# A change to a kernel

A Trainium2 kernel in raw Bass for eight cores. Each change is traced through the code before it is run; then its result is given, and at the end why.

## The inputs

The reference program's inputs, by name, type and shape, before any split over the cores:

~~~text
L0_attn_tokens: float32 [16, 2048, 1024]
L0_attn_norm_w: float32 [1024]
L0_attn_W_in: float32 [256, 1024]
L0_attn_b_in: float32 [256]
L0_attn_W_out: float32 [1024, 256]
L0_attn_b_out: float32 [1024]
L0_attn_W_skip: float32 [1024, 1024]
L0_attn_b_skip: float32 [1024]
L0_attn_log_decay: float32 [256]
L0_ffn_w1: float32 [4096, 1024]
L0_ffn_conv_w: float32 [4096, 1, 3]
L0_ffn_conv_b: float32 [4096]
L0_ffn_w2: float32 [1024, 4096]
L1_attn_wq: float32 [1024, 1024]
L1_attn_wk: float32 [1024, 1024]
L1_attn_wv: float32 [1024, 1024]
L1_attn_wo: float32 [1024, 1024]
L1_ffn_U1: float32 [1024, 256]
L1_ffn_V1: float32 [256, 4096]
L1_ffn_b1: float32 [4096]
L1_ffn_U2: float32 [4096, 256]
L1_ffn_V2: float32 [256, 1024]
L1_ffn_b2: float32 [1024]
~~~

## The kernel

This version passes the check below. Parts that the changes do not touch are left out, as marked.

~~~python
import contextlib
import numpy as np
import concourse.bass as bass
import concourse.mybir as mybir
from concourse.bass_utils import run_bass_kernel_spmd
F32 = mybir.dt.float32
BF16 = mybir.dt.bfloat16
F16 = mybir.dt.float16
FP8 = mybir.dt.float8e4
I16 = mybir.dt.int16
AF = mybir.ActivationFunctionType
ALU = mybir.AluOpType
AX = mybir.AxisListType
NCORE = 8
B, S, D = 16, 2048, 1024
BPC = B // NCORE
TOK = BPC * S
NT = TOK // 128
# ... lines 19 to 25 stand in the diff
        self.sem, self.n = sem, 0
    def step(self):
        self.n += 1
        return self.sem, 1
    def last(self):
        return self.sem, self.n
class Signals:
    def __init__(self, nc, stk):
        def sem(name):
            return stk.enter_context(nc.semaphore(name))
        def sems(name, n):
            return [sem("%s%d" % (name, i)) for i in range(n)]
        self.own_v, self.own_g = sem("own_v"), sem("own_g")
        self.con_v, self.con_s, self.con_g = sem("con_v"), sem("con_s"), sem("con_g")
        self.ld_const, self.ld_win, self.ld_wout = sem("ld_const"), sem("ld_win"), sem("ld_wout")
        self.ld_wsk = sems("ld_wsk", 2)
        self.ld_low, self.ld_up, self.ld_rank = sem("ld_low"), sem("ld_up"), sem("ld_rank")
        self.ld_conv, self.ld_edge, self.ld_mask = sem("ld_conv"), sem("ld_edge"), sem("ld_mask")
        self.xio = sems("xio", XT)
        self.tile_io = sems("tile_io", 8)
        self.w_load = sems("w_load", 8)
        self.v_out, self.c_out = sems("v_out", 2), sems("c_out", 2)
        self.v_in = sems("v_in", 6)
        self.w_read, self.w_done = sem("w_read"), sem("w_done")
        self.w_acc, self.w_tot, self.w_mean = sem("w_acc"), sem("w_tot"), sem("w_mean")
        self.x_aggr, self.x_small, self.x_norm = sem("x_aggr"), sem("x_small"), sem("x_norm")
        self.x_turn, self.x_take = sem("x_turn"), sem("x_take")
        self.y_mm, self.y_pre, self.y_ln = sem("y_mm"), sem("y_pre"), sem("y_ln")
        self.y_small, self.y_scaled, self.y_done = sem("y_small"), sem("y_scaled"), sem("y_done")
        self.a_up, self.a_u, self.a_scan = sem("a_up"), sem("a_u"), sem("a_scan")
        self.a_sb, self.a_skip = sem("a_sb"), sem("a_skip")
        self.q_mean, self.q_cen, self.q_max = sem("q_mean"), sem("q_cen"), sem("q_max")
        self.q_scale, self.q_z, self.q_int = sem("q_scale"), sem("q_z"), sem("q_int")
        self.q_turn, self.q_take = sem("q_turn"), sem("q_take")
        self.c_up, self.c_mid, self.c_tap = sem("c_up"), sem("c_mid"), sem("c_tap")
        self.c_silu, self.c_edge, self.c_ext = sem("c_silu"), sem("c_edge"), sem("c_ext")
        self.c_fold, self.c_maxT, self.c_qmax = sem("c_fold"), sem("c_maxT"), sem("c_qmax")
        self.c_rep, self.c_s2, self.c_qs = sem("c_rep"), sem("c_s2"), sem("c_qs")
        self.c_u, self.c_r, self.c_int = sem("c_u"), sem("c_r"), sem("c_int")
        self.c_down, self.c_pst, self.c_pv = sem("c_down"), sem("c_pst"), sem("c_pv")
        self.c_tl, self.c_res = sem("c_tl"), sem("c_res")
        self.e_v, self.e_g, self.e_s, self.e_p = sem("e_v"), sem("e_g"), sem("e_s"), sem("e_p")
        self.b_sel, self.b_scl, self.b_pp = sem("b_sel"), sem("b_scl"), sem("b_pp")
        self.b_ev_v, self.b_ev_s, self.b_vev = sem("b_ev_v"), sem("b_ev_s"), sem("b_vev")
        self.b_S, self.b_nb, self.b_exp = sem("b_S"), sem("b_nb"), sem("b_exp")
        self.b_flip, self.b_prA, self.b_prV = sem("b_flip"), sem("b_prA"), sem("b_prV")
        self.b_av, self.b_cx = sem("b_av"), sem("b_cx")
        self.o_max, self.o_ss, self.o_small = sem("o_max"), sem("o_ss"), sem("o_small")
        self.o_z, self.o_int, self.o_turn = sem("o_z"), sem("o_int"), sem("o_turn")
        self.o_take, self.o_mm, self.o_cl = sem("o_take"), sem("o_mm"), sem("o_cl")
        self.o_pm, self.o_tl, self.o_x3 = sem("o_pm"), sem("o_tl"), sem("o_x3")
        self.f_p, self.f_pT, self.f_h = sem("f_p"), sem("f_pT"), sem("f_h")
        self.f_hs, self.f_q, self.f_qv, self.f_qs = sem("f_hs"), sem("f_q"), sem("f_qv"), sem("f_qs")
class Dram:
    def __init__(self, nc):
        def ext(name, shape):
            return nc.dram_tensor(name, shape, F32, kind="ExternalInput").ap()
        self.x = ext("x", [TOK, 1024])
        self.y = nc.dram_tensor("y", [TOK, 1024], F32, kind="ExternalOutput").ap()
        self.x1 = nc.dram_tensor("x1", [TOK, 1024], F32, kind="Internal").ap()
        self.x2 = nc.dram_tensor("x2", [TOK, 1024], F32, kind="Internal").ap()
# ... lines 87 to 109 left out
class Memory:
# ... lines 111 to 121 left out
    def common(self, stk):
        def sb(name, shape, dt):
            return stk.enter_context(self.nc.sbuf_tensor(name, shape, dt))
        self.ident = sb("ident", [128, 128], BF16)
        self.identf = sb("identf", [128, 128], F32)
        self.idh = sb("idh", [128, 128], F16)
        self.ones = sb("ones", [128, 128], F32)
        self.cmagic = sb("cmagic", [128, 1], F32)
        self.expo = sb("expo", [128, 2, 4], F32)
        self.w1 = sb("c_w1", [128, 8, 4096], FP8)
        self.f_mwc = sb("c_mwc", [128, 2], F32)
        self.f_rs = sb("c_rscale", [128, 2], F32)
        self.f_acc = [sb("c_acc%d" % i, [128, 33], F32) for i in range(2)]
        self.t_mwc = sb("b_mwc", [128, 4], F32)
        self.t_rs = sb("b_rscale", [128, 4], F32)
        self.t_acc = [sb("b_acc%d" % i, [128, 33], F32) for i in range(4)]
        flat = self.w1[:].rearrange("p c f -> p (c f)")
        self.tern = {nm: flat[:, 8192 * i:8192 * (i + 1)].rearrange("p (c e) -> p c e", e=1024)
                     for i, nm in enumerate("oqkv")}
        self.spare = flat[:, 8192:32768]
        self.h2a = sb("c_h2a", [128, 32, 512], BF16)
        self.cxs = [sb("c_xs%d" % i, [128, 1024], F32) for i in range(4)]
        self.cbst = [sb("c_bst%d" % i, [128, 2, 6], F32) for i in range(4)]
        self.cmv = [sb("c_mv%d" % i, [128, 4, 2], F32) for i in range(2)]
        self.csm = [sb("c_sm%d" % i, [128, 8, 4], F32) for i in range(2)]
        self.cw = sb("c_cw", [128, 3, 32], F32)
        self.cb = sb("c_cb", [128, 32], F32)
        area = self.h2a[:].rearrange("p c t -> p (c t)").bitcast(F32)
        self.bxs = [area[:, 4096 * i:4096 * (i + 1)].rearrange("p (s d) -> p s d", s=4)
                    for i in range(2)]
        self.bbst = sb("b_bst", [128, 4, 2, 6], F32)
        self.bmv = [sb("b_mv%d" % i, [128, 4, 2], F32) for i in range(2)]
        self.bsm = [sb("b_sm%d" % i, [128, 12, 4], F32) for i in range(2)]
        self.cqk = sb("b_cqk", [128, 1], F32)
        self.ocs = [self.bxs[i // 4][:, i % 4, :] for i in range(8)]
        self.osm = [sb("o_sm%d" % i, [128, 9, 4], F32) for i in range(3)]
        self.scl0 = sb("b_scl0", [128, 2, 64], F32)
        self.edge = sb("c_edge", [128, 32, 16], BF16)
        self.qeT = sb("c_qeT", [128, 8, 48], BF16)
        area = self.qeT[:].rearrange("p c t -> p (c t)").bitcast(F32)
        self.sel = area[:, 0:128].rearrange("p (h a) -> p h a", a=8)
        self.og = area[:, 128:144]
        area = self.edge[:].rearrange("p c e -> p (c e)")
        self.ogs = area[:, 0:128].bitcast(F32).rearrange("p (s g) -> p s g", g=16)
        self.msk = area[0:8, 256:512].rearrange("p (n h a) -> p n h a", n=2, a=8)
    def scan(self, stk):
        def sb(name, shape, dt):
            return stk.enter_context(self.nc.sbuf_tensor(name, shape, dt))
        def ps(name, shape, dt):
            return stk.enter_context(self.nc.psum_tensor(name, shape, dt))
        self.win = sb("a_win", [128, 8, 256], BF16)
        self.wsk = sb("a_wsk", [128, 8, 1024], BF16)
        self.wout = sb("a_wout", [128, 2, 1024], BF16)
        self.normw = sb("a_normw", [128, 8], F32)
        self.b_in = sb("a_bin", [128, 2], F32)
        self.decay = sb("a_decay", [128, 2, 512], F32)
        self.dec_c = sb("a_decc", [128, 4], F32)
        self.b3 = sb("a_b3", [96, 1024], BF16)
        self.ones3 = sb("a_ones3", [96, 128], BF16)
        self.st_in = sb("a_stin", [128, 8, 256], F32)
        self.st_sk = self.w1[:].rearrange("p c f -> p (c f)").bitcast(F32).rearrange(
            "p (c e) -> p c e", e=1024)
        more = [sb("a_wst%d" % i, [128, 1024], F32) for i in range(2)]
        self.a_scr = [sb("a_scr%d" % i, [128, 1024], BF16)[:] for i in range(2)]
# ... lines 186 to 192 stand in the diff
                     for i in range(2)]
        scan = area[:, 8192:16384].bitcast(F32).rearrange("p (n i t) -> p n i t", n=4, i=2)
        self.us = [scan[:, i] for i in range(2)]
        self.ss = [scan[:, 2 + i] for i in range(2)]
        self.sbf = [sb("a_sbf%d" % i, [128, 2, 512], BF16) for i in range(2)]
        self.tt = [sb("a_tt%d" % i, [128, 1024], F32) for i in range(3)]
        self.abst = [sb("a_bst%d" % i, [128, 2, 6], F32) for i in range(4)]
        self.apv = [sb("a_pv%d" % i, [128, 8], F32) for i in range(12)]
        self.apo = [sb("a_po%d" % i, [128, 5], F32) for i in range(3)]
        self.psU = [ps("a_psU%d" % i, [128, 512], F32) for i in range(2)]
        self.apsT = [ps("a_psT%d" % i, [128, 8, 128], BF16) for i in range(2)]
        self.psY = [ps("a_psY%d" % i, [128, 1024], F32) for i in range(2)]
    def ffn(self, stk):
        def sb(name, shape, dt):
            return stk.enter_context(self.nc.sbuf_tensor(name, shape, dt))
        def ps(name, shape, dt):
            return stk.enter_context(self.nc.psum_tensor(name, shape, dt))
        self.w2 = sb("c_w2", [128, 32, 1024], FP8)
        self.czt = sb("c_zt", [128, 1024], F16)
        self.cxq = sb("c_xq", [128, 1024], BF16)
        cxqT0 = sb("c_xqT0", [128, 8, 512], BF16)
        self.cv = [sb("c_cv%d" % i, [128, 512], F32) for i in range(4)]
        self.mxb = sb("c_mxb", [128, 2, 512], BF16)
        self.mnb = sb("c_mnb", [128, 2, 512], BF16)
        self.cxqT = [cxqT0, sb("c_xqT1", [128, 8, 512], BF16)]
        self.h2 = [self.h2a, sb("c_h2b", [128, 32, 512], BF16)]
        self.uf = [sb("c_uf%d" % i, [128, 4, 128], F32) for i in range(4)]
        ur = sb("c_ur", [128, 2, 4, 128], F16)
        self.ur = [ur[:, i] for i in range(2)]
        self.s2rep = sb("c_s2rep", [128, 512], F32)
        self.cxr = [sb("c_xr%d" % i, [128, 1024], F32) for i in range(2)]
        self.ctl = sb("c_tl", [128, 1024], F32)
        self.qs = [sb("c_qs%d" % i, [128, 5, 4], F32) for i in range(3)]
        self.cpv = [sb("c_pv%d" % i, [128, 6], F32) for i in range(2)]
        self.ste = sb("c_ste", [48, 2, 6], F32)
        self.ve = sb("c_ve", [48, 9], F32)
        self.psH = [ps("c_psH%d" % i, [128, 512], F32) for i in range(2)]
        self.psX = ps("c_psX", [128, 8, 128], BF16)
        self.psR = ps("c_psR", [128, 512], F32)
        self.psO = [ps("c_psO%d" % i, [128, 1024], F32) for i in range(2)]
        spare = self.h2[1][:].rearrange("p c t -> p (c t)")
        self.w2_ring = [spare.bitcast(F32)[:, 1024 * i:1024 * (i + 1)] for i in range(8)]
        self.w2_scr = [ur[:].rearrange("p n c t -> p (n c t)").bitcast(BF16), self.s2rep[:].bitcast(BF16)]
        self.xe = self.cxr[1][0:48]
        self.ze = self.uf[0][0:48].rearrange("p c t -> p (c t)").bitcast(F16)
        self.qe = self.uf[1][0:48].rearrange("p c t -> p (c t)").bitcast(BF16)
        self.he = self.uf[2][:].rearrange("p c t -> p (c t)")[:, 0:384].rearrange(
            "p (c e k) -> p c e k", c=8, k=3)
        self.hs = [self.uf[3][:].rearrange("p c t -> p (c t)")[:, 128 * i:128 * (i + 1)].rearrange(
            "p (c e) -> p c e", c=8) for i in range(2)]
        self.t_ring = [b[:] for b in self.cxs] + [
            self.cxqT[b][:].rearrange("p c t -> p (c t)").bitcast(F32)[:, 1024 * n:1024 * (n + 1)]
            for b in range(2) for n in range(2)]
        self.t_scr = [self.czt[:].bitcast(BF16), self.cxq[:]]
    def attention(self, stk):
        def sb(name, shape, dt):
            return stk.enter_context(self.nc.sbuf_tensor(name, shape, dt))
        def ps(name, shape, dt):
            return stk.enter_context(self.nc.psum_tensor(name, shape, dt))
        qg0 = sb("b_qg0", [72, 4, 16, 128], BF16)
        kg0 = sb("b_kg0", [72, 4, 16, 128], BF16)
# ... lines 254 to 281 left out
    def tail(self, stk):
        def sb(name, shape, dt):
            return stk.enter_context(self.nc.sbuf_tensor(name, shape, dt))
# ... lines 285 to 292 left out
        self.fxs = self.cxs + [sb("f_xs%d" % i, [128, 1024], F32) for i in range(4, XT)]
# ... lines 294 to 313 left out
def x_loaded(n):
    return 32 * (n // XR) + 16
def x_stored(n):
    return 32 * (n // XR) + 32
def fx_base(slot):
    return 32 * len(range(slot, NT, XR)) if slot < XR else 0
# ... lines 320 to 359 left out
               s.reads + len(s.steps), s.rounds)
    return a, c, s, r
W_SCAN, W_FFN, W_SUM, W_RND = streams()
def load_piece(E, m, s, p, ring, src, j, first=()):
    _, w, n = p.steps[j]
    old = j - p.slots
    if old < 0:
        for sem, value in first:
            E.wait_ge(sem, value)
    elif p.steps[old][0] == "sum":
        E.wait_ge(s.w_read, p.read(old))
    else:
        E.wait_ge(s.w_done, p.round_no[old])
    E.dma_start(out=ring[j % p.slots], in_=src[w][n]).then_inc(s.w_load[j % p.slots], 16)
def read_piece(E, m, s, p, ring, scr, acc, rs, mean, j):
    kind, w, n = p.steps[j]
    st = ring[j % p.slots]
    E.wait_ge(s.w_load[j % p.slots], p.loaded(j))
    if kind == "sum":
        E.activation(scr[j % 2], st, AF.Abs, accum_out=acc[w][:, n:n + 1])._wait_ge(
            s.w_read, max(p.read(j - 2), 0)).then_inc(s.w_read, 1)
    else:
        E.activation(integers(st), st, AF.Identity, scale=rs[:, w:w + 1])._wait_ge(
            s.w_mean, mean[w]).then_inc(s.w_read, 1)
def integers(st):
    return st.bitcast(I16)[:, 0:1024]
def settle_piece(E, m, s, p, ring, dst, j):
    kind, w, n = p.steps[j]
    if kind != "round":
        return
    E.tensor_scalar(dst(w, n), integers(ring[j % p.slots]), 1.0, -1.0, ALU.min, ALU.max, saturate=False)._wait_ge(
        s.w_read, p.read(j)).then_inc(s.w_done, 1)
def mean_sums(E, s, p, acc, n, no, w):
    E.reduce_sum(acc[:, 32:33], acc[:, 0:n], axis=AX.X)._wait_ge(
        s.w_read, p.last_read(w)).then_inc(s.w_acc, 1)
def mean_total(E, m, s, out, acc, no):
    E.wait_ge(s.w_acc, no)
    E.matmul(out[:, 0:1], m.ones[:], acc[:, 32:33], start=True, stop=True).then_inc(s.w_tot, 1)
def mean_close(E, s, own, total, mwc, rs, n, no):
    E.tensor_scalar(mwc, total[:, 0:1], 1.0 / (131072 * n), 1e-5, ALU.mult, ALU.max)._wait_ge(
        s.w_tot, no).then_inc(*own.step())
    E.reciprocal(rs, mwc)._wait_ge(*own.last()).then_inc(s.w_mean, 1)
F_MEAN = (1, 2)
T_MEAN = (3, 4, 5, 6)
CQK = 7
def scan_steps(n):
    return [c for c in range(5 * n // 2, 5 * (n + 1) // 2) if c < len(W_SCAN.steps) + W_SCAN.lag]
def scan_sync(E, m, s, d):
    x_t, src = tiles(d.x), w_sources(d)
    wsk_r = d.w_skip_t.rearrange("(c p) e -> p c e", p=128)
    ring_first = {0: [(s.con_g, 2)], 1: [(s.con_g, 2)], 2: [(s.con_v, 3)], 3: [(s.con_v, 3)]}
    def fetch(n):
        if n >= XR:
            E.wait_ge(s.xio[n % XR], x_stored(n - XR))
        E.dma_start(out=m.axs[n % XR][:], in_=x_t[n]).then_inc(s.xio[n % XR], 16)
    for n in range(4):
        fetch(n)
    E.dma_start(out=m.st_in[:], in_=d.w_in_t.rearrange("(c p) n -> p c n", p=128)).then_inc(
        s.ld_win, 16)
    for j in range(2):
        E.dma_start(out=m.st_sk[:, 4 * j:4 * j + 4, :], in_=wsk_r[:, 4 * j:4 * j + 4, :]).then_inc(
# ... lines 421 to 437 stand in the diff
                for j in range(W_SCAN.slots):
                    load_piece(E, m, s, W_SCAN, m.a_ring, src, j, ring_first.get(j, ()))
            j = c - W_SCAN.lag + W_SCAN.slots
            if W_SCAN.slots <= j < len(W_SCAN.steps):
                load_piece(E, m, s, W_SCAN, m.a_ring, src, j)
def w_sources(d):
    return [[d.w1_t[128 * (n // 4):128 * (n // 4 + 1), 1024 * (n % 4):1024 * (n % 4 + 1)]
             for n in range(32)],
            [d.w2_t[128 * n:128 * (n + 1), :] for n in range(32)]]
def scan_scalar(E, m, s, d):
    y_t = tiles(d.x1)
    for dst, src in ((m.normw[:], d.norm_w[:]), (m.b_in[:], d.b_in[:]),
                     (m.tt[0][0:1, :], d.b_out[:]), (m.tt[1][0:1, :], d.b_skip[:]),
                     (m.dec_c[:, 0:2], d.log_decay[:])):
        E.dma_start(out=dst, in_=src).then_inc(s.ld_const, 16)
    E.activation(m.dec_c[:, 2:4], m.dec_c[:, 0:2], AF.Sigmoid)._wait_ge(s.ld_const, 80).then_inc(
        s.con_s, 1)
    def norm(n):
        v = m.apv[n % 12]
        if n >= 2:
            E.wait_ge(s.x_turn, n - 1)
        E.activation(m.axr[n % 2][:], m.axs[n % XR][:], AF.Identity, bias=v[:, 6:7],
                     scale=v[:, 4:5])._wait_ge(s.x_small, n + 1).then_inc(s.x_norm, 1)
    def project(k):
        for i in range(2):
            E.activation(m.us[k % 2][:, i, :], m.psU[i][:], AF.Identity,
                         bias=m.b_in[:, i:i + 1])._wait_ge(s.a_up, 2 * k + i + 1).then_inc(s.a_u, 1)
    def states(k):
        if k >= 2:
            E.wait_ge(s.y_mm, 4 * (k - 2) + 4)
        for i in range(2):
            E.copy(m.sbf[k % 2][:, i, :], m.ss[k % 2][:, i, :])._wait_ge(
                s.a_scan, 2 * k + i + 1).then_inc(s.a_sb, 1)
    def rescale(n):
        o, y = m.apo[n % 3], m.tt[n % 3]
        E.activation(y[:], y[:], AF.Identity, bias=o[:, 4:5], scale=o[:, 3:4])._wait_ge(
            s.y_small, n + 1).then_inc(s.y_scaled, 1)
    def put(n):
        E.wait_ge(s.y_done, n + 1)
        E.dma_start(out=y_t[n], in_=m.axs[n % XR][:]).then_inc(s.xio[n % XR], 16)
    for n in range(4):
        norm(n)
    project(0)
    for c in range(1, 8, 2):
        ins = E.activation(m.wsk[:, c, :], m.st_sk[:, c, :], AF.Identity,
                           scale=m.normw[:, c:c + 1])._wait_ge(s.ld_wsk[c // 4], 16)
        if c == 7:
            ins.then_inc(s.con_s, 1)
    states(0)
# ... lines 487 to 492 stand in the diff
            if c < len(W_SCAN.steps):
# ... lines 494 to 501 stand in the diff
            states(n // 4 + 1)
def scan_vector(E, m, s, own):
    for buf, value in ((m.ones, 1.0), (m.cmagic, MAGIC)):
        E.memset(buf[:], value)
    E.memset(m.expo[:, 0], -0.5)
    E.memset(m.expo[:, 1], -1.0)
    E.memset(m.identf[:], 1.0).then_inc(s.con_v, 1)
    E.tensor_copy(m.idh[:], m.identf[:])._wait_ge(s.con_g, 1)
    E.tensor_copy(m.ident[:], m.identf[:]).then_inc(s.con_v, 1)
    E.memset(m.ones3[:], 1.0)
    E.memset(m.b3[:], 0.0).then_inc(*own.step())
    cleared = own.last()
    def stats(n):
        bs, v, x = m.abst[n % 2], m.apv[n % 12], m.axs[n % XR]
        if n >= 2:
            E.wait_ge(s.x_aggr, n - 1)
        E.bn_stats(bs[:, 0, :], x[:, 0:512])._wait_ge(s.xio[n % XR], x_loaded(n))
        E.bn_stats(bs[:, 1, :], x[:, 512:1024]).then_inc(*own.step())
        E.bn_aggr(v[:, 0:2], bs[:])._wait_ge(*own.last()).then_inc(s.x_aggr, 1)
    def take(n):
        k, t = n // 4, n % 4
        if k >= 2:
            E.wait_ge(s.a_skip, 4 * (k - 2) + 4)
        E.tensor_copy(m.axrT[k % 2][:, :, 128 * t:128 * (t + 1)], m.apsT[n % 2][:])._wait_ge(
            s.x_turn, n + 1).then_inc(s.x_take, 1)
    def project(k):
        for i in range(2):
            init = 0.0 if k % 4 == 0 else m.ss[(k - 1) % 2][:, i, 511:512]
            if k >= 2:
                E.wait_ge(s.a_sb, 2 * (k - 2) + i + 1)
            if k:
                E.wait_ge(s.a_scan, 2 * (k - 1) + i + 1)
            else:
                E.wait_ge(s.con_g, 3)
            E.tensor_tensor_scan(m.ss[k % 2][:, i, :], m.decay[:, i, :], m.us[k % 2][:, i, :], init,
                                 ALU.mult, ALU.add)._wait_ge(s.a_u, 2 * k + i + 1).then_inc(s.a_scan, 1)
    def join(n):
        v, o, x, y, bs = m.apv[n % 12], m.apo[n % 3], m.axs[n % XR], m.tt[n % 3], m.abst[2 + n % 2]
        if n >= 3:
            E.wait_ge(s.y_done, n - 2)
        E.wait_ge(s.y_mm, n + 1)
        E.scalar_tensor_tensor(y[:, 0:512], x[:, 0:512], v[:, 5:6], m.psY[n % 2][:, 0:512],
                               ALU.mult, ALU.add)
        E.scalar_tensor_tensor(y[:, 512:1024], x[:, 512:1024], v[:, 5:6], m.psY[n % 2][:, 512:1024],
                               ALU.mult, ALU.add).then_inc(s.y_pre, 1)
        E.bn_stats(bs[:, 0, :], y[:, 0:512])._wait_ge(s.y_pre, n + 1)
        E.bn_stats(bs[:, 1, :], y[:, 512:1024]).then_inc(*own.step())
        E.bn_aggr(o[:, 0:2], bs[:])._wait_ge(*own.last()).then_inc(s.y_ln, 1)
    def biases():
        total, rest = m.tt[0][0:1, :], m.tt[2][0:1, :]
        E.wait_ge(*cleared)
        E.tensor_tensor(total, total, m.tt[1][0:1, :], ALU.add)._wait_ge(
            s.ld_const, 80).then_inc(*own.step())
        for row in (0, 32, 64):
            ins = E.tensor_copy(m.b3[row:row + 1, :], total)._wait_ge(*own.last())
            if row < 64:
                ins.then_inc(*own.step())
                E.tensor_copy(rest, m.b3[row:row + 1, :])._wait_ge(*own.last()).then_inc(*own.step())
                E.tensor_tensor(total, total, rest, ALU.subtract)._wait_ge(
                    *own.last()).then_inc(*own.step())
    for n in range(4):
        stats(n)
    for n in range(4):
        take(n)
    biases()
    for c in range(0, 8, 2):
        E.tensor_scalar(m.wsk[:, c, :], m.st_sk[:, c, :], m.normw[:, c:c + 1], None,
                        ALU.mult)._wait_ge(s.ld_wsk[c // 4], 16)
    for i in range(2):
        ins = E.tensor_copy(m.wout[:, i, :], m.st_out[:, i, :])._wait_ge(s.ld_wout, 16)
        if i == 1:
            ins.then_inc(s.con_v, 1)
# ... lines 574 to 586 stand in the diff
            join(n)
        if n + 1 < NT and n % 4 == 3:
            project(n // 4 + 1)
        for c in scan_steps(n):
            if c >= W_SCAN.lag:
                settle_piece(E, m, s, W_SCAN, m.a_ring, w1_piece(m), c - W_SCAN.lag)
        if n >= 29:
            for i in range(2 * n - 58, 2 * n - 56):
                measure_vector(E, m, s, own, i, 0)
def w1_piece(m):
    return lambda w, n: m.w1[:, n // 4, 1024 * (n % 4):1024 * (n % 4 + 1)]
def scan_tensor(E, m, s):
    def turn(n):
        if n >= 2:
            E.wait_ge(s.x_take, n - 1)
        E.wait_ge(s.x_norm, n + 1)
        for c in range(8):
            ins = E.transpose(m.apsT[n % 2][:, c, :], m.axr[n % 2][:, 128 * c:128 * (c + 1)], m.ident[:])
        ins.then_inc(s.x_turn, 1)
    def project(k):
        E.wait_ge(s.x_take, 4 * k + 4)
        for i in range(2):
            if k:
                E.wait_ge(s.a_u, 2 * (k - 1) + i + 1)
            for c in range(8):
                ins = E.matmul(m.psU[i][:], m.win[:, c, 128 * i:128 * (i + 1)], m.axrT[k % 2][:, c, :],
                               start=(c == 0), stop=(c == 7))
            ins.then_inc(s.a_up, 1)
    def skip(n):
        k, t = n // 4, n % 4
        if n >= 2:
            E.wait_ge(s.y_pre, n - 1)
        for half in range(2):
            cols = slice(512 * half, 512 * (half + 1))
            E.matmul(m.psY[n % 2][:, cols], m.ones3[:], m.b3[:, cols], start=True, stop=False)
            E.wait_ge(s.x_take, 4 * k + 4)
            for c in range(8):
                ins = E.matmul(m.psY[n % 2][:, cols], m.axrT[k % 2][:, c, 128 * t:128 * (t + 1)],
                               m.wsk[:, c, cols], start=False, stop=False)
        ins.then_inc(s.a_skip, 1)
    def outer(n):
        k, t = n // 4, n % 4
        for half in range(2):
            cols = slice(512 * half, 512 * (half + 1))
            for i in range(2):
                E.wait_ge(s.a_sb, 2 * k + i + 1)
                ins = E.matmul(m.psY[n % 2][:, cols], m.sbf[k % 2][:, i, 128 * t:128 * (t + 1)],
                               m.wout[:, i, cols], start=False, stop=(i == 1))
        ins.then_inc(s.y_mm, 1)
    E.wait_ge(s.con_v, 2)
    for n in range(4):
        turn(n)
    E.wait_ge(s.con_g, 2)
    project(0)
    E.wait_ge(s.con_v, 3)
    E.wait_ge(s.con_s, 2)
    skip(0)
    turn(4)
    for n in range(NT + 4):
        if n == 14:
            E.wait_ge(s.a_u, 7)
            mean_total(E, m, s, m.psU[0], m.f_acc[0], 1)
        if n + 5 < NT:
            turn(n + 5)
        if n < NT:
            outer(n)
        if n + 1 < NT:
            skip(n + 1)
        if n + 2 < NT and n % 4 == 2:
            if n == 14:
                E.wait_ge(s.w_mean, 1)
            project(n // 4 + 1)
def scan_gpsimd(E, m, s, own):
    E.affine_select(m.identf[:], m.identf[:], [[-1, 128]], ALU.is_equal, 0.0, base=0,
                    channel_multiplier=1)._wait_ge(s.con_v, 1).then_inc(s.con_g, 1)
    E.memset(m.decay[:], 1.0)
    def small(n):
        v = m.apv[n % 12]
        E.tensor_scalar(v[:, 2:3], v[:, 1:2], 1.0 + 1e-4, 1e-9, ALU.mult, ALU.add)._wait_ge(
            s.x_aggr, n + 1)
        E.tensor_scalar(v[:, 3:4], v[:, 1:2], 1e-5, None, ALU.add).then_inc(*own.step())
        E.tensor_tensor(v[:, 4:6], v[:, 2:4], m.expo[:, 0, 0:2], ALU.pow)._wait_ge(
            *own.last()).then_inc(*own.step())
        E.tensor_scalar(v[:, 6:7], v[:, 0:1], -1.0, v[:, 4:5], ALU.mult, ALU.mult)._wait_ge(
            *own.last()).then_inc(s.x_small, 1)
    def finish(n):
        o = m.apo[n % 3]
        E.tensor_scalar(o[:, 2:3], o[:, 1:2], 1e-5, None, ALU.add)._wait_ge(
            s.y_ln, n + 1).then_inc(*own.step())
        E.tensor_tensor(o[:, 3:4], o[:, 2:3], m.expo[:, 0, 0:1], ALU.pow)._wait_ge(
            *own.last()).then_inc(*own.step())
        E.tensor_scalar(o[:, 4:5], o[:, 0:1], -1.0, o[:, 3:4], ALU.mult, ALU.mult)._wait_ge(
            *own.last()).then_inc(s.y_small, 1)
    def leave(n):
        x, y = m.axs[n % XR], m.tt[n % 3]
        E.tensor_tensor(x[:], y[:], x[:], ALU.add)._wait_ge(s.y_scaled, n + 1).then_inc(s.y_done, 1)
    for n in range(4):
        small(n)
    E.wait_ge(s.ld_const, 80)
    for c in range(8):
        if c == 0:
            E.wait_ge(s.ld_win, 16)
        ins = E.tensor_scalar(m.win[:, c, :], m.st_in[:, c, :], m.normw[:, c:c + 1], 1.0, ALU.mult,
                              ALU.mult)
    ins.then_inc(s.con_g, 1)
    E.wait_ge(s.con_s, 1)
    for i in range(2):
# ... lines 694 to 704 stand in the diff
            finish(n)
        if n >= 29:
            for i in range(2 * n - 58, 2 * n - 56):
                measure_gpsimd(E, m, s, own, i, 0)
def measure_vector(E, m, s, own, i, k):
    mv, sm = m.cmv[k % 2], m.csm[k % 2]
    if i in (0, 2, 4, 6):
        t = i // 2
        n = 4 * k + t
        x, bs = m.cxs[n % 4], m.cbst[n % 2]
        if n >= 2:
            E.wait_ge(s.q_mean, n - 1)
        E.bn_stats(bs[:, 0, :], x[:, 0:512])._wait_ge(s.tile_io[n % 4], 16 * k + 16)
        E.bn_stats(bs[:, 1, :], x[:, 512:1024]).then_inc(*own.step())
        if k >= 2:
            E.wait_ge(s.q_scale, k - 1)
        E.bn_aggr(mv[:, t, :], bs[:])._wait_ge(*own.last()).then_inc(s.q_mean, 1)
    if i in (3, 5, 7, 9):
        t = (i - 3) // 2
        n = 4 * k + t
        E.reduce_max(sm[:, 0, t:t + 1], m.cxs[n % 4][:], axis=AX.X,
                     apply_absolute_value=True)._wait_ge(s.q_cen, n + 1).then_inc(s.q_max, 1)
def measure_gpsimd(E, m, s, own, i, k):
    mv, sm = m.cmv[k % 2], m.csm[k % 2]
    if i in (1, 3, 5, 7):
        t = i // 2
        n = 4 * k + t
        x = m.cxs[n % 4]
        E.tensor_scalar(x[:], x[:], -1.0, mv[:, t, 0:1], ALU.mult, ALU.add)._wait_ge(
            s.q_mean, n + 1).then_inc(s.q_cen, 1)
    if i == 11:
        am, ve, rs, a, a7, rc, iv, _ = (sm[:, j, :] for j in range(8))
        if k >= 2:
            E.wait_ge(s.q_int, 4 * (k - 2) + 4)
        E.tensor_scalar(ve, mv[:, :, 1], 1e-5, None, ALU.add)._wait_ge(
            s.q_max, 4 * k + 4).then_inc(*own.step())
        E.tensor_tensor(rs, ve, m.expo[:, 0, :], ALU.pow)._wait_ge(*own.last()).then_inc(*own.step())
        E.tensor_tensor(a, am, rs, ALU.mult)._wait_ge(*own.last()).then_inc(*own.step())
        E.tensor_scalar(a7, a, 1e-5, 1.0 / 127.0, ALU.max, ALU.mult)._wait_ge(
            *own.last()).then_inc(*own.step())
        E.tensor_tensor(rc, a7, m.expo[:, 1, :], ALU.pow)._wait_ge(*own.last()).then_inc(*own.step())
        E.tensor_tensor(iv, rc, rs, ALU.mult)._wait_ge(*own.last()).then_inc(*own.step())
        E.tensor_scalar(iv, iv, -1.0, None, ALU.mult)._wait_ge(*own.last()).then_inc(s.q_scale, 1)
SLOTS = [(k, i) for k in range(NW + 2) for i in range(32)]
ROUNDING = {}
for _n in range(32):
    ROUNDING.setdefault(4 + _n // 2 if _n < 8 else _n, []).append(_n)
EDGE_AT = {}
for _c in range(0, 32, 4):
    EDGE_AT.setdefault(max(_c + 1, 4 * (_c // 8) + 16), []).append(_c)
EXT_AT = {_g + 17: (_g,) for _g in range(15)}
def rounded(k, i):
    return [32 * (k - 1) + n for n in ROUNDING.get(i, ())] if 0 <= k - 1 < NW else []
def before(k, i):
    return (k, i - 1) if i else (k - 1, 31)
def ended(k, i, d):
    g = 32 * k + i - d - 47
    return g // 8 if g >= 0 and g % 8 == 0 and g // 8 < NT else None
def down_piece(k, i):
    g = 32 * (k - 1) + i - 8
    return g if 0 <= g < 32 * NW else None
def w2_places(k, i):
    if k or i == 13 or i > 29:
        return []
    first = 2 * i - (0 if i < 13 else 2)
    return [first, first + 1]
def sum_places(k, i):
    if k != NW - 1 or i < 4:
        return []
    first = (i - 4) + len([j for j in range(4, i) if j % 6 == 0])
    return [first, first + 1] if i % 6 == 0 else [first]
def round_place(k, i):
    c = 32 * (k - NW) + i - 3
    return c if 0 <= c <= 32 else None
def quant_times(i, first):
    return (i - first) // 3 if i in (first, first + 3, first + 6, first + 9) else None
def edge_rows(w):
    t0 = 512 * w
    lo = t0 if w % 4 == 0 else t0 - 1
    hi = t0 + 512 if w % 4 == 3 else t0 + 513
    return t0, lo, hi, 6 * w + (1 if w % 4 == 0 else 0)
def t_sources(d):
    return [[d.wq[nm][128 * c:128 * (c + 1), :] for c in range(8)] for nm in "qkvo"]
def ffn_sync(E, m, s, d):
    x_t, y_t = tiles(d.x1), tiles(d.x2)
    w_src, t_src = w_sources(d), t_sources(d)
    def fetch(n):
        E.wait_ge(s.q_z, n - 3)
        E.dma_start(out=m.cxs[n % 4][:], in_=x_t[n]).then_inc(s.tile_io[n % 4], 16)
    def fetch_residual(n):
        if n >= 2:
            E.wait_ge(s.tile_io[4 + n % 2], r_stored(n - 2))
        elif n:
            E.wait_ge(s.e_p, 1)
        E.dma_start(out=m.cxr[n % 2][:], in_=x_t[n]).then_inc(s.tile_io[4 + n % 2], 16)
    for n in range(24, NT):
# ... lines 801 to 807 stand in the diff
        fetch(n + 4)
    E.wait_ge(s.e_v, 1)
    for w in range(NW):
        t0, lo, hi, r0 = edge_rows(w)
        E.dma_start(out=m.xe[r0:6 * w + 3, :], in_=d.x1[lo:t0 + 2, :]).then_inc(s.ld_edge, 16)
        E.dma_start(out=m.xe[6 * w + 3:6 * w + 3 + hi - t0 - 510, :],
                    in_=d.x1[t0 + 510:hi, :]).then_inc(s.ld_edge, 16)
    fetch_residual(0)
    for k, i in SLOTS:
        for c in w2_places(k, i):
            if c + 6 < len(W_FFN.steps):
                if c < 2:
                    E.wait_ge(s.y_mm, NT)
                load_piece(E, m, s, W_FFN, m.w2_ring, w_src, c + 6)
        t = ended(k, i, 3)
        if t is not None:
            E.wait_ge(s.c_res, t + 1)
            E.dma_start(out=y_t[t], in_=m.cxr[t % 2][:]).then_inc(s.tile_io[4 + t % 2], 16)
            if t + 2 < NT:
                fetch_residual(t + 2)
        if (k, i) == (NW - 1, 0):
            for j in range(6):
                first = [(s.q_z, NT - 3 + j)] if j < 4 else [(s.c_up, 32 * (NW - 1))]
                load_piece(E, m, s, W_SUM, m.t_ring, t_src, j, first)
        for c in sum_places(k, i):
            if c and c + 5 < 32:
                load_piece(E, m, s, W_SUM, m.t_ring, t_src, c + 5)
        if (k, i) == (NW, 0):
            for j in range(8):
                first = ([(s.w_read, W_SUM.read((30, 31, 26, 27, 28, 29)[j]))] if j < 6
                         else [(s.c_up, 32 * NW)])
                load_piece(E, m, s, W_RND, m.t_ring, t_src, j, first)
        c = round_place(k, i)
        if c and c + 7 < 32:
            load_piece(E, m, s, W_RND, m.t_ring, t_src, c + 7)
        if k + 1 < NW and quant_times(i, 13) is not None:
            n = 4 * (k + 1) + quant_times(i, 13)
            if n + 4 < NT:
                fetch(n + 4)
        if (k, i) == (NW, 8):
            E.wait_ge(s.c_down, 32 * (NW - 2) + 32)
            for b in range(2):
                E.wait_ge(s.tile_io[4 + b], r_stored(6 + b))
            for b in range(2):
                attn_fetch(E, m, s, d, b)
        if (k, i) == (0, 24):
            fetch_residual(1)
def attn_fetch(E, m, s, d, k):
    x_t = d.x2.rearrange("(k s p) d -> k p s d", p=128, s=4)
    if k >= 2:
        E.wait_ge(s.q_z, NT + 4 * (k - 2) + 4)
    E.dma_start(out=m.bxs[k % 2], in_=x_t[k]).then_inc(s.tile_io[6 + k % 2], 16)
def ffn_scalar(E, m, s):
    def quantise(n):
        E.wait_ge(s.q_scale, n // 4 + 1)
        if n:
            E.wait_ge(s.q_int, n)
        E.activation(m.czt[:], m.cxs[n % 4][:], AF.Identity, bias=m.cmagic[:],
                     scale=m.csm[n // 4 % 2][:, 6, n % 4:n % 4 + 1]).then_inc(s.q_z, 1)
    E.wait_ge(s.ld_conv, 32)
    for n in range(4):
        quantise(n)
    for k, i in SLOTS:
# ... lines 871 to 881 left out
        for c in w2_places(k, i):
            read_piece(E, m, s, W_FFN, m.w2_ring, m.w2_scr, m.f_acc, m.f_rs, F_MEAN, c)
# ... lines 884 to 923 left out
def ffn_vector(E, m, s, own):
# ... lines 925 to 1009 left out
    for k, i in SLOTS:
# ... lines 1011 to 1014 left out
        if (k, i) == (0, 13):
            mean_sums(E, s, W_FFN, m.f_acc[1], 32, 2, 1)
# ... lines 1017 to 1026 left out
        for c in w2_places(k, i):
            if c == 26:
                E.wait_ge(s.y_mm, NT)
            settle_piece(E, m, s, W_FFN, m.w2_ring, lambda w, n: m.w2[:, n, :], c)
# ... lines 1031 to 1450 left out
    E.dma_start(out=m.ocs[n % 8], in_=tiles(d.ctx)[n]).then_inc(s.tile_io[n % 8], 16)
# ... lines 1452 to 1713 left out
def tail_sync(E, m, s, d):
    x_t, y_t = tiles(d.x2), tiles(d.y)
    def fetch_x(n):
        if n >= XT:
            E.wait_ge(s.xio[n % XT], fx_stored(n - XT))
        E.dma_start(out=m.fxs[n % XT][:], in_=x_t[n]).then_inc(s.xio[n % XT], 16)
# ... lines 1720 to 1723 left out
    E.dma_start(out=m.b1[:], in_=d.b1[:]).then_inc(s.ld_const, 16)
    E.dma_start(out=m.b2rep[:], in_=d.b2[:].broadcast_to([128, 1024])).then_inc(s.ld_const, 16)
    for g in TSLOTS:
        n = due(g, OUT + 5)
        if n is not None:
            E.wait_ge(s.y_done, NT + n + 1)
            E.dma_start(out=y_t[n], in_=m.fxs[n % XT][:]).then_inc(s.xio[n % XT], 16)
# ... lines 1731 to 1737 left out
    for n in range(NT - XT, NT):
        E.wait_ge(s.xio[n % XT], fx_stored(n))
def tail_scalar(E, m, s):
# ... lines 1741 to 1750 left out
        E.activation(m.otl, target(m, n), AF.Identity, bias=v[:, 4:5], scale=v[:, 3:4])._wait_ge(
            s.o_pm, n + 1).then_inc(s.o_tl, 1)
    def norm(n):
        v = m.fpv[n % 2]
        if n >= 2:
            E.wait_ge(s.x_turn, NT + n - 1)
        E.activation(m.fxn[n % 2][:], m.fxs[n % XT][:], AF.Identity, bias=v[:, 4:5],
                     scale=v[:, 3:4])._wait_ge(s.x_small, NT + n + 1).then_inc(s.x_norm, 1)
# ... lines 1759 to 1773 left out
    for g in TSLOTS:
# ... lines 1775 to 1785 left out
        if n is not None:
            norm(n)
# ... lines 1788 to 1798 left out
def tail_vector(E, m, s, own):
# ... lines 1800 to 1817 left out
    def stats(n):
        bs, v, x = m.fbst[n % 2], m.fpv[n % 2], m.fxs[n % XT]
        if n >= 2:
            E.wait_ge(s.x_norm, NT + n - 1)
        E.bn_stats(bs[:, 0, :], x[:, 0:512])._wait_ge(s.o_x3, n + 1)
        E.bn_stats(bs[:, 1, :], x[:, 512:1024]).then_inc(*own.step())
        E.bn_aggr(v[:, 0:2], bs[:])._wait_ge(*own.last()).then_inc(s.x_aggr, 1)
# ... lines 1825 to 1854 left out
    for g in TSLOTS:
# ... lines 1856 to 1865 left out
        if n is not None:
            stats(n)
# ... lines 1868 to 1985 left out
def tail_gpsimd(E, m, s, d, own):
# ... lines 1987 to 1998 left out
    def residual(n):
        x = m.fxs[n % XT]
        E.wait_ge(s.xio[n % XT], fx_loaded(n))
        E.tensor_tensor(x[:], m.otl, x[:], ALU.add)._wait_ge(s.o_tl, n + 1).then_inc(s.o_x3, 1)
    def small(n):
        v = m.fpv[n % 2]
        E.tensor_scalar(v[:, 2:3], v[:, 1:2], 1e-5, None, ALU.add)._wait_ge(
            s.x_aggr, NT + n + 1).then_inc(*own.step())
        E.tensor_tensor(v[:, 3:4], v[:, 2:3], m.expo[:, 0, 0:1], ALU.pow)._wait_ge(
            *own.last()).then_inc(*own.step())
        E.tensor_scalar(v[:, 4:5], v[:, 0:1], -1.0, v[:, 3:4], ALU.mult, ALU.mult)._wait_ge(
            *own.last()).then_inc(s.x_small, 1)
# ... lines 2011 to 2023 left out
    E.dma_start(out=m.u1[:], in_=d.u1.rearrange("(c p) n -> p c n", p=128)).then_inc(s.ld_low, 16)
    for j in range(2):
        E.dma_start(out=m.v1[:, :, 2048 * j:2048 * (j + 1)],
                    in_=v1_r[:, :, 2048 * j:2048 * (j + 1)]).then_inc(s.ld_up, 16)
        E.dma_start(out=m.u2[:, 16 * j:16 * (j + 1), :],
                    in_=u2_r[:, 16 * j:16 * (j + 1), :]).then_inc(s.ld_rank, 16)
    E.dma_start(out=m.v2[:], in_=d.v2.rearrange("(c p) f -> p c f", p=128)).then_inc(s.ld_rank, 16)
    for g in TSLOTS:
# ... lines 2032 to 2038 left out
        if n is not None:
            small(n)
# ... lines 2041 to 2061 left out
    own = Own(s.own_v)
# ... lines 2063 to 2072 left out
    own = Own(s.own_g)
# ... lines 2074 to 2152 left out
~~~

## The check

Each version is built for the chip and then run in the instruction-level simulator with its race detector on. The run must end, and the outputs must be finite and agree with the reference within bounds. A version can fail by a data race, a semaphore race, a deadlock, NaN or inf, wrong values, a read of memory that it has not written, or a refusal by the build. The simulator fills memory that was never written with NaN and refuses most reads of bytes that still belong to an earlier tile.

## Change 1, to the kernel above

~~~diff
--- before.py
+++ after.py
@@ -19,7 +19,7 @@
 NW = TOK // 512
 MAGIC = 1536.0
 BIG = 1.0e30
-XR = 12
+XR = 14
 XT = 14
 class Own:
     def __init__(self, sem):
@@ -186,7 +186,8 @@
         self.st_out = sb("a_stout", [128, 2, 1024], F32)
         self.a_ring = [buf[:].rearrange("p c f -> p (c f)")[:, 1024 * i:1024 * (i + 1)]
                        for buf in (self.st_in, self.st_out) for i in range(2)] + [b[:] for b in more]
-        self.axs = [sb("a_xs%d" % i, [128, 1024], F32) for i in range(8)] + self.cxs
+        own = [sb("a_xs%d" % i, [128, 1024], F32) for i in range(10)]
+        self.axs = own[0:4] + self.cxs + own[4:10]
         self.axr = [sb("a_xr%d" % i, [128, 1024], BF16) for i in range(2)]
         area = self.h2a[:].rearrange("p c t -> p (c t)")
         self.axrT = [area[:, 4096 * i:4096 * (i + 1)].rearrange("p (c t) -> p c t", c=8)
@@ -421,17 +422,17 @@
             s.ld_wsk[j], 16)
     E.dma_start(out=m.st_out[:], in_=d.w_out_t.rearrange("(c p) e -> p c e", p=128)).then_inc(
         s.ld_wout, 16)
-    for n in range(4, 12):
+    for n in range(4, 13):
         fetch(n)
     E.dma_start(out=m.cw[:], in_=d.conv_w[:]).then_inc(s.ld_conv, 16)
     E.dma_start(out=m.cb[:], in_=d.conv_b[:]).then_inc(s.ld_conv, 16)
     for n in range(NT + 4):
-        if n >= 4 and n + 8 < NT:
-            fetch(n + 8)
+        if n >= 4 and n + 9 < NT:
+            fetch(n + 9)
         if n == 28:
             for i in range(4):
                 E.wait_ge(s.xio[i], x_stored(i))
-                E.wait_ge(s.xio[8 + i], x_stored(20 + i))
+                E.wait_ge(s.xio[4 + i], x_stored(18 + i))
                 E.dma_start(out=m.cxs[i][:], in_=tiles(d.x1)[i]).then_inc(s.tile_io[i], 16)
         for c in scan_steps(n):
             if c == 0:
@@ -487,6 +488,8 @@
     norm(4)
     norm(5)
     for n in range(NT + 4):
+        if n + 6 < NT:
+            norm(n + 6)
         if n + 1 < NT and n % 4 == 3:
             project(n // 4 + 1)
         for c in scan_steps(n):
@@ -494,8 +497,6 @@
                 read_piece(E, m, s, W_SCAN, m.a_ring, m.a_scr, m.f_acc, m.f_rs, F_MEAN, c)
         if 1 <= n <= NT:
             rescale(n - 1)
-        if n + 6 < NT:
-            norm(n + 6)
         if 3 <= n < NT + 3:
             put(n - 3)
         if n + 1 < NT and n % 4 == 3:
@@ -574,13 +575,14 @@
     stats(4)
     project(0)
     stats(5)
+    stats(6)
     take(4)
     for n in range(NT + 4):
         if n == 14:
             mean_sums(E, s, W_SCAN, m.f_acc[0], 32, 1, 0)
             mean_close(E, s, own, m.psU[0], m.f_mwc[:, 0:1], m.f_rs[:, 0:1], 32, 1)
-        if n + 6 < NT:
-            stats(n + 6)
+        if n + 7 < NT:
+            stats(n + 7)
         if n + 5 < NT:
             take(n + 5)
         if n < NT:
@@ -694,11 +696,11 @@
         ins = E.tensor_scalar(m.decay[:, i, :], m.decay[:, i, :], m.dec_c[:, 2 + i:3 + i], 1.0, ALU.mult,
                               ALU.mult)
     ins.then_inc(s.con_g, 1)
-    for n in range(4, 6):
+    for n in range(4, 7):
         small(n)
     for n in range(NT + 4):
-        if n + 6 < NT:
-            small(n + 6)
+        if n + 7 < NT:
+            small(n + 7)
         if 2 <= n < NT + 2:
             leave(n - 2)
         if n < NT:
@@ -801,7 +803,7 @@
         E.wait_ge(s.xio[n % XR], x_stored(n))
         if n >= 26:
             load_piece(E, m, s, W_FFN, m.w2_ring, w_src, n - 26)
-    for n in range(20, 24):
+    for n in range(18, 24):
         E.wait_ge(s.xio[n % XR], x_stored(n))
     E.wait_ge(s.y_done, NT)
     for n in range(4):
~~~

### Trace

1. The diff, hunk by hunk.
- `XR = 14`: modulus of `axs` slots and `xio` counts; it feeds `x_loaded`, `x_stored`, `fx_base`.
- `axs`: ten own buffers instead of eight (8 KiB more per partition), ordered `own[0:4] + self.cxs + own[4:10]`.
- `scan_sync`: prefetch 4..12, then `fetch(n + 9)`; at n = 28 the waits name slots 4..7 and tiles 18..21.
- `scan_scalar`: `norm(n + 6)` moves to the head of the trip.
- `scan_vector`: `stats(6)` in the prelude, then `stats(n + 7)`.
- `scan_gpsimd`: `small` 4..6 in the prelude, then `small(n + 7)`.
- `ffn_sync`: closing waits run over tiles 18..23 instead of 20..23. The loop `for n in range(24, NT)` with its `load_piece` is untouched.

2. Slots and counts. TOK = 4096, so NT = 32. `axs` has 4 + 4 + 6 = 14 entries, and `xio` has XT = 14 semaphores. Slots 0..3 hold three tiles each (0, 14, 28 up to 3, 17, 31); slots 4..13 hold two (4, 18 up to 13, 27). `x_stored(18)` = 64 and `x_stored(28)` = 96. `fx_base` gives 96 for slots 0..3 and 64 for slots 4..13, which is 32 per tile. The counts close.

3. Does SBUF still hold it? Common, in bytes: constants up to `expo` 1572, `w1` 32768, scales and accumulators 840, `h2a` 32768, `cxs` 16384, `cbst` to `cb` 1024, `bbst` to `osm` 1076, `scl0` 512, `edge` and `qeT` 1792. Total 88736.
Scan: `win`, `wsk`, `wout` 24576; `normw`, `b_in`, `decay`, `dec_c` 4152; `b3`, `ones3` 2304; `st_in` 8192; `more` 8192; `a_scr` 4096; `st_out` 8192; own buffers 40960; `axr` 4096; `sbf` 4096; `tt` 12288; `abst`, `apv`, `apo` 636. Total 121780.
Together 210516. The Trainium skill's SBUF page gives about 208 KiB usable, so about 2300 remain before padding. Rounding the small tensors up to 32 bytes costs about 600. Lines 111-121 are left out; on the printed tensors it fits.

4. Does the deeper fetch deadlock? Sync trip 5 runs `fetch(14)`, waiting for tile 0's store, which is `put(0)` in scalar trip 3. In general trip n waits for tile n - 5, put in scalar trip n - 2; before it was tile n - 4, trip n - 1. This is looser. The last fetch is tile 31 at n = 22, waiting for tile 17 (scalar trip 20). Vector `stats(n + 7)` uses a load issued in sync trip n - 2, the same distance as before.

5. Can the hoisted `norm(n + 6)` close a cycle? It needs `x_turn` ≥ n + 5, so `turn(n + 4)` in tensor trip n - 1, and `x_small` ≥ n + 7, so `small(n + 6)` in gpsimd trip n - 1. At n = 0, `norm(6)` needs `turn(4)` and `small(6)`, both in preludes. At n = 13, `norm(19)` needs `turn(17)` (tensor trip 12) and gpsimd trip 12, whose predecessor `leave(9)` needs `rescale(9)`, scalar trip 10. At n = 15, `norm(21)` needs `turn(19)`, behind `mean_total`; that waits for `a_u` 7 (scalar trip 11) and the sums in `w_read`. The last is `norm(31)` at n = 25. None depends on a later command of the same scalar trip. It closes as far as the printed lines go (the lag of `W_SCAN` is left out).

6. `apv` reuse. `stats(n + 7)` rewrites `apv[(n + 7) % 12]`, last used by tile n - 5, whose `join` ended five vector trips earlier and whose `norm` is behind `x_turn`. This closes.

7. `cxs` at n = 28. Slots 4..7 last hold tiles 18..21, and `E.wait_ge(s.xio[4 + i], x_stored(18 + i))` asks for 64 on each. The x1 source tiles 0..3 are covered by `x_stored(i)` = 32. This hand-over is ordered.

8. `ffn_sync` covers all stores: 24..31 in the loop and 18..23 after it; earlier tiles are implied by refetches. But the loop loads while it waits: at n = 26, `load_piece(E, m, s, W_FFN, m.w2_ring, w_src, n - 26)` fills ring 0. Is that memory free by then?

9. Placement. Scan (121780) and ffn tensors cannot both be resident beside 88736, so they share addresses after common. Offsets there, taken in declaration order:
- ffn: `w2` 32768, `czt` and `cxq` to 36864, `c_xqT0` to 45056, `cv` to 53248, `mxb` and `mnb` to 57344, `c_xqT1` to 65536, then `c_h2b` 65536..98304. `w2_ring[i]` starts at 65536 + 4096·i.
- scan: everything before `a_xs0` sums to 59704, so `a_xs1` is about 63800..67896, `a_xs2` about 67896..71992, `a_xs3` to 76088, `a_xs4` to 80184.
Ring 0, 65536..69632, lies on `a_xs1` and `a_xs2`; ring 1 on `a_xs2` and `a_xs3`; ring 2 on `a_xs3` and `a_xs4`. Padding of tens of bytes does not change this.

10. Test against the old numbers. With XR = 12, `a_xs1` and `a_xs2` last held tiles 25 and 26, and ring 0 was loaded after the wait for tile 26. Ring 5 lay on `a_xs6` and `a_xs7` (tiles 30, 31), loaded after tile 31. The old loop matches the layout tile by tile, supporting the placement although the stage-switching lines are left out.

11. New occupants. `a_xs1`, `a_xs2`, `a_xs3` are slots 1, 2, 3, whose last tiles are 29, 30, 31. At n = 26 sync has waited for stores 24, 25 and 26 only, then issues ring 0. For j = 0, `old` = 0 - `p.slots` is negative and `first` is empty, so `load_piece` adds no wait. Tile 26 is put in scalar trip 29. Tile 29 is added by `leave(29)` in gpsimd trip 31 and put in scalar trip 32; tile 30 follows a trip later. The DMA write of ring 0 is unordered with `leave(29)`'s read and write of `axs[1]` and with the store DMA of tile 29; likewise for tile 30 in `axs[2]`. Rings 1 and 2 (n = 27, 28) repeat it with tiles 30 and 31. The waits for tiles 29..31 come later in the same queue and cannot hold back an issued DMA. The DMA page says the available order is the completion semaphore, and none is awaited here.

12. Rings 3..5 lie on `a_xs4`..`a_xs7`, slots 8..11, tiles 22..25. At n = 29 ring 3 overwrites `a_xs4` and `a_xs5`, tiles 22 and 23, before their explicit waits. Their stores were issued earlier on the scalar queue.

13. Weighing. Space, counts and queue cycles close. The first fault is ring 0 overwriting `a_xs1` and `a_xs2` while tiles 29 and 30 are live. No wait covers it on any schedule. Wrong values could follow, but the race detector should meet the unordered pair first. The forecast is a data race between the early `w2_ring` load and the reordered `axs` buffers.

Verdict before the run: it fails with a data race (chance of passing: 4 in 100).

### Result

The version failed with a data race.

~~~text
RaceCondition: Single-core race (core 0)
WRITE(c_h2b) without proper synchronization with prior op READ(a_xs1) which is DVE instruction #348, but this WRITE is only synchronized with DVE instructions through #345. The current op is SDMA packets on HWDGE queue of SP (qSPDynamicHW) engines 0,1,2,3,4,5,6,7,8,9,10,11,12,13,14,15 (#112 on engine 0).
Prior Instruction I-5751 : DVE TensorScalarPtr out=[dt.float32@a_tt2_set:[[1024, 128], [1, 512]]] in=[dt.float32@a_xs1_set:[[1024, 128], [1, 512]], dt.float32@a_pv5_set+5:[[8, 128], [1, 1]], dt.float32@a_psY1_set:[[1024, 128], [1, 512]]] op0=AluOpType.mult reverse0=False op1=AluOpType.add reverse1=False apply_transpose=False is_tensor_scalar_addr=False is_scalar_tensor_tensor=True is_tensor_tensor_scan=False negate_second_output=False 
Current Instruction I-255 :  SP DMACopy out=[dt.float32@c_h2b_set:[[8192, 128], [1, 1024]]] in=[dt.float32@c_w2t_set+786432:[[1024, 128], [1, 1024]]] queue=qSPDynamicHW mode=Copy oob_is_err=True cce_op=AluOpType.bypass single_packet=False ant_dge_precooked=True  update:S[w_load0]+=16
~~~

## Trying a fix

Steps 8 to 11 already found this fault. The prior read is `join(29)`: `a_tt2`, `a_pv5`, `a_psY1`, `a_xs1`, DVE #348. The current write updates `w_load0`, ring 0 at n = 26, and is ordered only through #345. The repair must give own buffers 0..7 their former last tiles 24..31 at their former addresses.

~~~diff
--- before.py
+++ after.py
@@ -187,6 +187,5 @@
         self.a_ring = [buf[:].rearrange("p c f -> p (c f)")[:, 1024 * i:1024 * (i + 1)]
                        for buf in (self.st_in, self.st_out) for i in range(2)] + [b[:] for b in more]
-        own = [sb("a_xs%d" % i, [128, 1024], F32) for i in range(10)]
-        self.axs = own[0:4] + self.cxs + own[4:10]
+        own = [sb("a_xs%d" % i, [128, 1024], F32) for i in range(8)]
         self.axr = [sb("a_xr%d" % i, [128, 1024], BF16) for i in range(2)]
         area = self.h2a[:].rearrange("p c t -> p (c t)")
@@ -201,4 +200,6 @@
         self.apv = [sb("a_pv%d" % i, [128, 8], F32) for i in range(12)]
         self.apo = [sb("a_po%d" % i, [128, 5], F32) for i in range(3)]
+        own += [sb("a_xs%d" % i, [128, 1024], F32) for i in range(8, 10)]
+        self.axs = own[4:10] + self.cxs + own[0:4]
         self.psU = [ps("a_psU%d" % i, [128, 512], F32) for i in range(2)]
         self.apsT = [ps("a_psT%d" % i, [128, 8, 128], BF16) for i in range(2)]
@@ -431,7 +432,8 @@
             fetch(n + 9)
         if n == 28:
+            for i in range(6):
+                E.wait_ge(s.xio[4 + i], x_stored(18 + i))
             for i in range(4):
                 E.wait_ge(s.xio[i], x_stored(i))
-                E.wait_ge(s.xio[4 + i], x_stored(18 + i))
                 E.dma_start(out=m.cxs[i][:], in_=tiles(d.x1)[i]).then_inc(s.tile_io[i], 16)
         for c in scan_steps(n):
~~~

Slots 10..13 and 0..3 put tiles 24..31 back in `a_xs0` to `a_xs7`, so each ring load follows its stores. `cxs` holds tiles 20..23, the new buffers 18 and 19; sync awaits all six at n = 28, before the loads that `measure_vector` awaits. The space total stays the same. The new buffers end the scan area, under `cxr` and `ctl`; a left-out early ffn write there is the main risk, likely ordered by that hand-over. Chance of passing: 85 in 100.

The patched version passed the check.

The run confirms that restoring the last tiles of the eight old buffers cures the race at its source, with the deeper fetch, all 14 slots and the hoisted `norm` kept. Of these, nothing is given up. The six waits at n = 28 make the closing `range(18, 24)` waits redundant; whether those for 18 and 19 are needed so early was not tested alone. The forecast guessed at left-out ffn lines. The try's word "must" is too strong: as printed, moving the ring loads behind the waits for the tiles that their bytes now hold would also order them; that was not run. The patched version was not run on a chip.

## Why change 1 failed

The deciding rule, from code and message, is that a wait covers only the accesses ordered before the increments it waits for: the waits up to tile 26's store reach DVE #345, and `join(29)` begins its reads at #348. In the passing kernel `a_xs1` and `a_xs2` last held tiles 25 and 26, which the waits ahead of the first ring load covered. Change 1 made these tiles 29 and 30 and left the load where it was. A chip can be harmed too: nothing in the code holds the DMA behind `join(29)`, and `leave(29)` still writes those bytes (not run).

The trace in hindsight. Steps 9 to 11 decided it. They name `leave(29)` and the store where the message names the earlier read in `join(29)`; all are left unordered by the same wait.

Step 11 is false in "sync has waited for stores 24, 25 and 26 only": refetches had already waited for tiles 0..17, and the trip n = 28 of `scan_sync` for 18..21. Tiles 27..31 were open.

The message bears out step 9's placement of ring 0 over `a_xs1`, which rested on left-out stage lines. Step 5 rested partly on the left-out `W_SCAN` lag.

Tiles 22 and 23 of step 12 sit in `cxs` in the patched version, and sync waits for their stores at n = 28 of `scan_sync`, before any load into `w2_ring`.

To carry over. When a ring's depth or buffer order changes, recompute which tile each physical buffer holds last, and check that every next-stage write to those bytes is ordered, by a wait or by a chain of waits, after that tile's last use.
